# A change to a kernel

A Trainium2 kernel in raw Bass. Each change is traced through the code before it is run; then its result is given, and at the end why.

## The inputs

From the reference program:

~~~python
kernel_name = 'mk_perceiver_d1_seqx_r2_a2e981'
~~~

The reference program's inputs, by name, type and shape:

~~~text
x: float32 [2, 128, 2048]
ctx_4096: float32 [2, 2048, 2048]
L0_xattn_x1_scale: float32 [1]
L0_xattn_x1_zp: float32 [1]
L0_xattn_x2_scale: float32 [1]
L0_xattn_x2_zp: float32 [1]
L0_attn_attn_qkvw: float32 [2048, 6144]
L0_attn_attn_qkvb: float32 [6144]
L0_attn_attn_ow: float32 [2048, 2048]
L0_attn_attn_ob: float32 [2048]
L0_ffn_W_base: float32 [2048, 2048]
L0_ffn_b_base: float32 [2048]
L0_ffn_W_router: float32 [8, 2048]
L0_ffn_A: float32 [8, 16, 2048]
L0_ffn_B: float32 [8, 2048, 16]
~~~

## The kernel

This version passes the check below. Parts that the changes do not touch are left out, as marked.

~~~python
import concourse.bass as bass
from concourse import mybir
from contextlib import ExitStack
B, T, D = 2, 128, 2048
P = 128
HEADS, HD = 32, 64
EXPERTS, RANK = 8, 16
LORA_SCALING = 32.0 / RANK
EPS = 1e-5
KT = D // P
COLS = 512
CH = D // COLS
PIECES = 4
KP = KT // PIECES
PIECE = KP * COLS
GROUPS = HEADS * HD // COLS
TILES = COLS // P
AW = EXPERTS * RANK + EXPERTS
SCALE = HD ** -0.5
ROUND = 1.5 * 2.0 ** 23
QMAX, QMID = 255.0, 128.0
CTX_PIECES = B * CH * PIECES
CTX_SLOTS = 2 * PIECES
OW0 = 3 * GROUPS
BASE0 = OW0 + CH
LORA = BASE0 + 1
def perceiver_layer(nc, x_in, ctx_pieces, quant_in, qkv_pieces, qk_bias_in, v_bias_in, ow_pieces, ob_in,
                    base_pieces, base_bias_in, aw_pieces, expert_b_in, out):
    fp32, f32r, bf16, u32 = mybir.dt.float32, mybir.dt.float32r, mybir.dt.bfloat16, mybir.dt.uint32
    ALU = mybir.AluOpType
    ACT = mybir.ActivationFunctionType
    AX = mybir.AxisListType
    ctx = ExitStack()
    with ctx:
        def sb(name, shape, dt=fp32):
            return ctx.enter_context(nc.sbuf_tensor(name, shape, dt))
        def sem(name):
            return ctx.enter_context(nc.semaphore(name))
        x = sb("x", [P, B, D])
        xT_hi = sb("xT_hi", [P, KT, B * T], f32r)
        xT_lo = sb("xT_lo", [P, KT, B * T], f32r)
        attT_hi = sb("attT_hi", [P, KT, B * T], f32r)
        attT_lo = sb("attT_lo", [P, KT, B * T], f32r)
        raw = sb("raw", [P, PIECES, PIECE])
        hwT_hi, hwT_lo = (attT_lo[:, i, :] for i in range(2))
        expert_b_hi, expert_b_lo = (attT_hi[:, i * KT // 2:(i + 1) * KT // 2, :].rearrange("p k t -> p (k t)")
                                    for i in range(2))
        with nc.sbuf_tensor("ctx_raw", [P, CTX_SLOTS, PIECE], fp32) as ctx_raw:
# ... lines 49 to 51 left out
        group = sb("group", [P, 3, 1024])
        qT = group[:, 0, :].rearrange("p (t n) -> p t n", t=TILES)
        kT = group[:, 1, :].rearrange("p (t n) -> p t n", t=TILES)
        v = group[:, 2, :].rearrange("p (b n) -> p b n", b=B)
        xn = group[:, 0:2, :].rearrange("p a n -> p (a n)")
# ... lines 57 to 60 left out
        xqT = soft[:, :, :].rearrange("p a n -> p (a n)").bitcast(bf16).rearrange(
            "p (b k t) -> p b k t", b=B, k=KT)
        h_part = soft[:, 0, :]
        h = soft[:, 1, :]
# ... lines 65 to 71 left out
        ones_bf = sb("ones_bf", [P, P], bf16)
        qk_bias = sb("qk_bias", [P, 2 * KT])
        quant = sb("quant", [P, 4])
        inv_s1, inv_s2, off1, off2, s12, col_scale, off12 = (sb(n, [P, 1]) for n in (
# ... lines 76 to 80 left out
        var_eps, root, inv_root, better, rstd, xq_scale, xq_bias = (sb(n, [P, B]) for n in (
            "var_eps", "root", "inv_root", "better", "rstd", "xq_scale", "xq_bias"))
        row_max, neg_max, exp_sum, inv_sum = (sb(n, [P, 4, TILES]) for n in (
            "row_max", "neg_max", "exp_sum", "inv_sum"))
        expert_ids = sb("expert_ids", [P, EXPERTS])
# ... lines 86 to 91 left out
        top2_weight = sb("top2_weight", [P, B, 2])
        ps = ctx.enter_context(nc.psum_tensor("ps", [P, 8, COLS], fp32))
        SET_A, SET_B = 0, 2
        SCORES, PROBST, ATT = 4, 6, 7
        x_in_done = [sem(f"x_in_done{b}") for b in range(B)]
        quant_in_done = sem("quant_in_done")
        qk_bias_done = sem("qk_bias_done")
        ctx_in = [sem(f"ctx_in{s}") for s in range(CTX_SLOTS)]
        weights_in = [sem(f"weights_in{j}") for j in range(PIECES)]
        row_in = [sem(f"row_in{i}") for i in range(2)]
        constants = sem("constants")
        ident_zero = sem("ident_zero")
        setup = sem("setup")
        quant_ready = sem("quant_ready")
        root_arg, root_done = sem("root_arg"), sem("root_done")
        xq_affine = sem("xq_affine")
        xq_scaled = sem("xq_scaled")
        xq_ready = sem("xq_ready")
        xq_summed = sem("xq_summed")
        xq_turned = sem("xq_turned")
        xqT_ready = sem("xqT_ready")
        ctx_scaled = sem("ctx_scaled")
        ctx_rounded = sem("ctx_rounded")
        ctx_quantised = sem("ctx_quantised")
        ctx_used = sem("ctx_used")
        col_ready = sem("col_ready")
        x0_stats = sem("x0_stats")
        col_added = sem("col_added")
        x1_ready = sem("x1_ready")
        x1_stats = sem("x1_stats")
        normalised = sem("normalised")
        xn_turned = sem("xn_turned")
        xT_hi_ready = sem("xT_hi_ready")
        xT_ready = sem("xT_ready")
        w_hi_ready = sem("w_hi_ready")
        w_ready = sem("w_ready")
        w_used = sem("w_used")
        m0_done = sem("m0_done")
        qk_stored = sem("qk_stored")
        k0_stored = sem("k0_stored")
        v_stored = sem("v_stored")
        scored = sem("scored")
        max_ready, neg_max_ready = sem("max_ready"), sem("neg_max_ready")
        exp_ready = sem("exp_ready")
        inv_sum_ready = sem("inv_sum_ready")
        probs_ready = sem("probs_ready")
        probs_turned = sem("probs_turned")
        probsT_ready = sem("probsT_ready")
        att_done = sem("att_done")
        att_hi_ready = sem("att_hi_ready")
        att_ready = sem("att_ready")
        bias_added = sem("bias_added")
        x2_ready = sem("x2_ready")
        x2_stats = sem("x2_stats")
        h_part_ready = sem("h_part_ready")
        h_ready = sem("h_ready")
        route_exps = sem("route_exps")
        route_arg = sem("route_arg")
        hw_ready = sem("hw_ready")
        hw_turned = sem("hw_turned")
        hwT_ready = sem("hwT_ready")
        expert_b_hi_ready = sem("expert_b_hi_ready")
        expert_b_ready = sem("expert_b_ready")
        out_summed = sem("out_summed")
        out_ready = sem("out_ready")
        stored = sem("stored")
        block = ctx.enter_context(nc.Block())
        def ctx_slot(c, j):
            return c % 2 * PIECES + j
        def ctx_bank(n):
            return SET_A if n % 2 else SET_B
        def columns(n):
            return bass.ds(n * COLS, COLS)
        @block.sync
        def _(sp):
            sp.dma_start(quant[:, :], quant_in.partition_broadcast(P)).then_inc(quant_in_done, 16)
            sp.dma_start(x[:, 0, :], x_in[0, :, :]).then_inc(x_in_done[0], 16)
            def ctx_piece(c, slot):
                sp.dma_start(ctx_raw[:, slot, :], ctx_pieces[c, slot % PIECES, :, :]).then_inc(ctx_in[slot], 16)
# ... lines 171 to 173 left out
            for slot in range(PIECES, CTX_SLOTS):
                ctx_piece(1, slot)
            sp.dma_start(qk_bias[:, :], qk_bias_in).then_inc(qk_bias_done, 16)
            with sp.Fori(1, B * CH // 2) as pair:
                for slot in range(CTX_SLOTS):
                    sp.wait_ge(ctx_rounded, (pair - 1) * CTX_SLOTS + slot + 1)
                    ctx_piece(2 * pair + slot // PIECES, slot)
            def weight_piece(source, c, w, j):
                sp.wait_ge(w_ready, (w - 1) * PIECES + j + 1)
                width = source.shape[-1]
                sp.dma_start(raw[:, j, 0:width], source[c, j, :, :]).then_inc(weights_in[j], 16)
# ... lines 185 to 206 left out
        def _(pool):
# ... lines 208 to 217 left out
            for b in range(B):
                for n in range(CH):
                    pool.wait_ge(col_ready, b * CH + n + 1)
                    pool.tensor_tensor(col_term[:, :], col_term[:, :], x[:, b, columns(n)], ALU.add)\
                        .then_inc(col_added, 1)
            pool.wait_ge(ctx_used, CTX_PIECES)
# ... lines 224 to 226 left out
            for b in range(B):
                pool.wait_ge(normalised, b + 1)
                pool.tensor_tensor(x[:, b, :], x[:, b, :], rows[:, 1, :], ALU.add).then_inc(bias_added, 1)
            pool.wait_ge(bias_added, B)
            pool.dma_start(expert_b, expert_b_in).then_inc(row_in[1], 16)
# ... lines 232 to 234 left out
            for b in range(B):
                pool.wait_ge(normalised, B + b + 1)
                pool.tensor_tensor(x[:, b, :], x[:, b, :], rows[:, 0, :], ALU.add).then_inc(bias_added, 1)
        @block.scalar
        def _(act):
            def ln_root(k, b):
                act.wait_ge(root_arg, k)
                act.activation(root[:, b:b + 1], var_eps[:, b:b + 1], ACT.Sqrt).then_inc(root_done, 1)
            def xq_scale_shift(b):
                act.wait_ge(xq_affine, b + 1)
                if b:
                    act.wait_ge(xq_summed, b)
                act.activation(xn, x[:, b, :], ACT.Identity, scale=xq_scale[:, b:b + 1],
                               bias=xq_bias[:, b:b + 1]).then_inc(xq_scaled, 1)
            def xq_sums(b):
                act.wait_ge(xq_ready, b + 1)
                act.activation(xn, xq, ACT.Copy, accum_out=row_sum[:, b:b + 1]).then_inc(xq_summed, 1)
            def xq_copies(b):
                for i in range(2):
                    act.wait_ge(xq_turned, 2 * b + i + 1)
                    act.activation(xqT[:, b, 8 * i:8 * i + 8, :].rearrange("p k t -> p (k t)"),
                                   ps[:, 4 + 2 * b + i, :].bitcast(bf16), ACT.Copy).then_inc(xqT_ready, 1)
            def ctx_scale(c, j):
                part = ctx_raw[:, ctx_slot(c, j), :]
                act.wait_ge(ctx_in[ctx_slot(c, j)], 16 * (c // 2 + 1))
                act.activation(part, part, ACT.Identity, scale=inv_s2[:, 0:1],
                               bias=quant[:, 3:4]).then_inc(ctx_scaled, 1)
            def ctx_columns(b, n):
                c = b * CH + n
                act.wait_ge(ctx_used, PIECES * (c + 1))
                if not (b == 0 and isinstance(n, int) and n == 0):
                    act.wait_ge(x1_ready, c)
                act.activation(col_term[:, :], ps[:, ctx_bank(n) + 1, :], ACT.Identity, scale=col_scale[:, 0:1],
                               bias=row_term[:, b:b + 1]).then_inc(col_ready, 1)
            def xT_round(k, b, tiles=range(4)):
                for i in tiles:
                    act.wait_ge(xn_turned, k + i + 1)
                    act.activation(xT_hi[:, 4 * i:4 * i + 4, b * T:(b + 1) * T],
                                   ps[:, 4 + i, :].rearrange("p (k t) -> p k t", k=4), ACT.Copy)\
                       .then_inc(xT_hi_ready, 1)
            def ctx_scales(first, last):
                for p in range(first, last + 1):
                    ctx_scale(p // PIECES, p % PIECES)
            act.wait_ge(quant_ready, 1)
# ... lines 279 to 285 left out
            ln_root(2, 1)
            act.wait_ge(quant_ready, 2)
            ctx_columns(0, 0)
            ctx_scales(8, 8)
            xq_scale_shift(1)
            ctx_scales(9, 11)
            ctx_columns(0, 1)
            xq_sums(1)
            ctx_scales(12, 15)
            ctx_columns(0, 2)
            ctx_scales(16, 17)
            xq_copies(1)
            ctx_scales(18, 19)
            ctx_columns(0, 3)
            ctx_scales(20, 22)
            ln_root(3, 0)
            act.wait_ge(quant_ready, 3)
            ctx_scales(23, 23)
            ctx_columns(1, 0)
            ctx_scales(24, 26)
            xT_round(0, 0, range(0, 2))
            ctx_scales(27, 27)
            xT_round(0, 0, range(2, 4))
            ctx_columns(1, 1)
            ctx_scales(28, 30)
            ctx_columns(1, 2)
            ctx_scales(31, 31)
            def split(w, j, used=None, width=PIECE):
                act.wait_ge(weights_in[j], 16 * (w + 1))
                if used is not None:
                    act.wait_ge(w_used, used)
                if width == PIECE:
                    dst, src = w_hi[:, j, :], raw[:, j, :]
                else:
                    dst = w_hi[:, j, 0:2 * width].rearrange("p (k c) -> p k c", k=KP)[:, :, 0:AW]
                    src = raw[:, j, 0:width].rearrange("p (k c) -> p k c", k=KP)
                act.activation(dst, src, ACT.Copy).then_inc(w_hi_ready, 1)
            def split_next(w, j):
                split(w + 1, j, PIECES * w + j + 1)
            def store_qk(which, g, w, guard=None, tiles=range(TILES)):
                act.wait_ge(w_used, PIECES * (w + 1))
                if guard is not None:
                    act.wait_ge(*guard)
                dst, first = (qT, SET_A) if which == 0 else (kT, SET_B)
                for t in tiles:
                    ins = act.activation(dst[:, t, :], ps[:, first + t // 2, 256 * (t % 2):256 * (t % 2) + 256],
                                         ACT.Identity, bias=qk_bias[:, bass.ds(which * KT + g * TILES + t, 1)])
                ins.then_inc(qk_stored, 1)
            def exps(g, q):
                act.wait_ge(neg_max_ready, 4 * g + q + 1)
                if q >= 2:
                    act.wait_ge(probs_turned, 4 * g + q - 1)
                for t in range(TILES):
                    ins = act.activation(probs[:, q % 2, t * T:(t + 1) * T],
                                         ps[:, SCORES + q % 2, t * T:(t + 1) * T], ACT.Exp, scale=SCALE,
                                         bias=neg_max[:, q, t:t + 1], accum_out=exp_sum[:, q, t:t + 1])
                ins.then_inc(exp_ready, 1)
            def copy_probsT(g, q):
                act.wait_ge(probs_turned, 4 * g + q + 1)
                if q >= 2:
                    act.wait_ge(att_done, 2 * g + 1)
                act.activation(probsT[:, q % 2, :], ps[:, PROBST, :], ACT.Copy).then_inc(probsT_ready, 1)
            def att_round(g, b):
                act.wait_ge(att_done, 2 * g + b + 1)
                act.activation(attT_hi[:, bass.ds(g * TILES, TILES), b * T:(b + 1) * T],
                               ps[:, ATT, :].rearrange("p (t n) -> p t n", t=TILES), ACT.Copy)\
                   .then_inc(att_hi_ready, 1)
            act.wait_ge(ctx_rounded, CTX_PIECES - PIECES)
            split(0, 0)
            split(0, 1)
            ctx_columns(1, CH - 1)
            split(0, 2)
            ln_root(4, 1)
            split(0, 3)
            xT_round(4, 1)
            act.wait_ge(qk_bias_done, 16)
            for j in range(PIECES):
                split_next(0, j)
            for j in range(PIECES - 1):
                split_next(1, j)
            store_qk(0, 0, 1, (xn_turned, 8))
            split_next(1, 3)
            for j in range(PIECES - 1):
                split_next(2, j)
            store_qk(1, 0, 2, tiles=range(0, 2))
            split_next(2, 3)
            def attention_1(g, w):
                exps(g, 0)
                exps(g, 1)
                split_next(w, 0)
                copy_probsT(g, 0)
                split_next(w, 1)
                copy_probsT(g, 1)
                exps(g, 2)
                exps(g, 3)
                split_next(w, 2)
                att_round(g, 0)
                copy_probsT(g, 2)
            with act.Fori(1, GROUPS) as g:
                wq = 3 * g
                attention_1(g - 1, wq)
                store_qk(0, g, wq, (scored, 4 * g))
                split_next(wq, 3)
                copy_probsT(g - 1, 3)
                split_next(wq + 1, 0)
                att_round(g - 1, 1)
                split_next(wq + 1, 1)
                split_next(wq + 1, 2)
                store_qk(1, g, wq + 1)
                split_next(wq + 1, 3)
                for j in range(PIECES):
                    split_next(wq + 2, j)
            attention_1(GROUPS - 1, OW0)
            copy_probsT(GROUPS - 1, 3)
            att_round(GROUPS - 1, 1)
            split(OW0 + 1, 3, PIECES * OW0 + 6)
            for w in (OW0 + 1, OW0 + 2):
                for j in range(PIECES):
                    split_next(w, j)
            ln_root(5, 0)
            split_next(OW0 + 3, 0)
            split_next(OW0 + 3, 1)
            xT_round(8, 0)
            split_next(OW0 + 3, 2)
# ... lines 410 to 414 left out
            for j in range(PIECES):
                split(LORA, j, PIECES * BASE0 + j + 1, width=KP * AW)
            for j in range(PIECES):
                split_next(LORA, j)
            act.wait_ge(w_used, PIECES * (LORA + 1))
            for b in range(B):
                act.activation(h_part[:, b * AW:(b + 1) * AW], ps[:, 4 + b, AW:2 * AW], ACT.Copy)\
                   .then_inc(h_part_ready, 1)
            for b in range(B):
                act.wait_ge(route_arg, b + 1)
                act.activation(route_exp[:, b, :], h[:, b * AW + P:(b + 1) * AW], ACT.Exp,
                               bias=route_max[:, b:b + 1], accum_out=route_sum[:, b:b + 1])\
                   .then_inc(route_exps, 1)
            for w in (LORA + 1, LORA + 2):
# ... lines 429 to 431 left out
        def _(dve):
            steps = [0]
            def step(ins):
                steps[0] += 1
                ins.then_inc(setup, 1)
                dve.wait_ge(setup, steps[0])
            def ln_start(k, b):
                step(dve.bn_aggr(mean_var[:, b, :], stats[:, b, :, :].rearrange("p c s -> p (c s)")))
                dve.tensor_scalar(var_eps[:, b:b + 1], mean_var[:, b, 1:2], EPS, None, ALU.add)\
                   .then_inc(root_arg, 1)
            def ln_finish(k, b):
                dve.wait_ge(root_done, k)
                s = slice(b, b + 1)
                step(dve.reciprocal(inv_root[:, s], root[:, s]))
                step(dve.tensor_scalar(better[:, s], var_eps[:, s], inv_root[:, s], root[:, s], ALU.mult, ALU.add))
                step(dve.tensor_scalar(better[:, s], better[:, s], 0.5, None, ALU.mult))
                step(dve.reciprocal(rstd[:, s], better[:, s]))
            def normalise(b):
                dve.tensor_scalar(xn, x[:, b, :], mean_var[:, b, 0:1], rstd[:, b:b + 1], ALU.subtract, ALU.mult)\
                   .then_inc(normalised, 1)
            def quant_terms():
                dve.wait_ge(quant_in_done, 16)
                dve.reciprocal(inv_s1[:, :], quant[:, 0:1])
                dve.tensor_scalar(off1[:, :], quant[:, 1:2], -1.0, QMID, ALU.mult, ALU.add)
                dve.tensor_scalar(off2[:, :], quant[:, 3:4], -1.0, QMID, ALU.mult, ALU.add)
                step(dve.tensor_tensor(s12[:, :], quant[:, 0:1], quant[:, 2:3], ALU.mult))
                step(dve.tensor_tensor(off12[:, :], s12[:, :], off2[:, :], ALU.mult))
                dve.tensor_tensor(col_scale[:, :], s12[:, :], off1[:, :], ALU.mult)
                dve.reciprocal(inv_s2[:, :], quant[:, 2:3]).then_inc(quant_ready, 1)
            def to_integers(dst, a):
                return dve.tensor_scalar(dst, a, ROUND, ROUND + QMID, ALU.add, ALU.subtract)
            def cut(a):
                return dve.tensor_scalar(a, a, -QMID, QMAX - QMID, ALU.max, ALU.min)
            def ln1_stats(b, n):
                dve.bn_stats(stats[:, b, n, :], x[:, b, n * COLS:(n + 1) * COLS]).then_inc(x0_stats, 1)
            def ln1_start(b):
                dve.wait_ge(x0_stats, CH * (b + 1))
                ln_start(b + 1, b)
            def ln1_affine(b):
                ln_finish(b + 1, b)
                s = slice(b, b + 1)
                step(dve.tensor_scalar(xq_scale[:, s], rstd[:, s], inv_s1[:, 0:1], None, ALU.mult))
                step(dve.tensor_scalar(xq_bias[:, s], xq_scale[:, s], mean_var[:, b, 0:1], -1.0, ALU.mult, ALU.mult))
                dve.tensor_scalar(xq_bias[:, s], xq_bias[:, s], quant[:, 1:2], None, ALU.add).then_inc(xq_affine, 1)
            def ln1_quantise(b):
                dve.wait_ge(xq_scaled, b + 1)
                if b:
                    dve.wait_ge(xq_turned, 2)
                step(to_integers(xq, xn))
                cut(xq).then_inc(xq_ready, 1)
# ... lines 482 to 488 left out
            def ctx_cut(p):
                dve.wait_ge(ctx_rounded, p + 1)
                cut(ctx_q[:, p % PIECES, :]).then_inc(ctx_quantised, 1)
            def ctx_round(p):
                dve.wait_ge(ctx_scaled, p + 1)
                if p >= PIECES:
                    dve.wait_ge(ctx_used, p - PIECES + 1)
                to_integers(ctx_q[:, p % PIECES, :], ctx_raw[:, p % CTX_SLOTS, :]).then_inc(ctx_rounded, 1)
            def ctx_quantise(first, last):
                for p in range(first, last + 1):
                    ctx_round(p)
                    if p:
                        ctx_cut(p - 1)
            def x1_update(b, n):
                c = b * CH + n
                dve.wait_ge(col_added, c + 1)
                dve.scalar_tensor_tensor(out=x[:, b, columns(n)], in0=ps[:, ctx_bank(n), :], scalar=s12[:, 0:1],
                                         in1=col_term[:, :], op0=ALU.mult, op1=ALU.add).then_inc(x1_ready, 1)
                dve.wait_ge(x1_ready, c + 1)
                dve.bn_stats(stats[:, b, bass.ds(n, 1), :].rearrange("p a s -> p (a s)"), x[:, b, columns(n)])\
                   .then_inc(x1_stats, 1)
            def row_terms(b):
                dve.wait_ge(xq_summed, b + 1)
                step(dve.tensor_scalar(row_term[:, b:b + 1], off1[:, :], float(D), row_sum[:, b:b + 1],
                                       ALU.mult, ALU.add))
                dve.tensor_scalar(row_term[:, b:b + 1], row_term[:, b:b + 1], off12[:, 0:1], None,
                                  ALU.mult).then_inc(quant_ready, 1)
            def xT_rest(k, b, tiles=range(4)):
                for i in tiles:
                    dve.wait_ge(xT_hi_ready, k + i + 1)
                    part = xT_hi[:, 4 * i:4 * i + 4, b * T:(b + 1) * T].bitcast(fp32)
                    dve.tensor_tensor(xT_lo[:, 4 * i:4 * i + 4, b * T:(b + 1) * T],
                                      ps[:, 4 + i, :].rearrange("p (k t) -> p k t", k=4), part,
                                      ALU.subtract).then_inc(xT_ready, 1)
# ... lines 523 to 562 left out
            x1_update(1, 2)
            ctx_round(CTX_PIECES - 1)
            ctx_cut(CTX_PIECES - 1)
            def split(w, j, width=PIECE):
                dve.wait_ge(w_hi_ready, PIECES * w + j + 1)
                if width == PIECE:
                    dst, src, hi = w_lo[:, j, :], raw[:, j, :], w_hi[:, j, :].bitcast(fp32)
                else:
                    both = w_hi[:, j, 0:2 * width].rearrange("p (k c) -> p k c", k=KP)
                    dst, hi = both[:, :, AW:2 * AW], both[:, :, 0:AW].bitcast(fp32)
                    src = raw[:, j, 0:width].rearrange("p (k c) -> p k c", k=KP)
                dve.tensor_tensor(dst, src, hi, ALU.subtract).then_inc(w_ready, 1)
            split(0, 0)
            split(0, 1)
            x1_update(1, CH - 1)
            dve.wait_ge(x1_stats, 2 * CH)
            ln_start(4, 1)
            split(0, 2)
            ln_finish(4, 1)
            dve.wait_ge(xn_turned, 4)
            normalise(1)
            split(0, 3)
            xT_rest(4, 1)
            def store_v(g, w, bank):
                dve.wait_ge(w_used, PIECES * (w + 1))
                for b in range(B):
                    dve.tensor_tensor(v[:, b, :], ps[:, bank + b, :], rows[:, 0, columns(g)], ALU.add)\
                       .then_inc(v_stored, 1)
            dve.wait_ge(row_in[0], 16)
            for j in range(PIECES - 1):
                split(1, j)
            store_v(0, 0, SET_B)
            split(1, 3)
            for j in range(PIECES):
                split(2, j)
            for j in range(PIECES - 1):
                split(3, j)
            dve.wait_ge(qk_bias_done, 16)
            dve.wait_ge(w_used, PIECES * 3)
            for t in range(2, TILES):
                ins = dve.tensor_scalar(kT[:, t, :], ps[:, SET_B + t // 2, 256 * (t % 2):256 * (t % 2) + 256],
                                        qk_bias[:, KT + t:KT + t + 1], None, ALU.add)
            ins.then_inc(k0_stored, 1)
            def maxima(g, q):
                dve.wait_ge(scored, 4 * g + q + 1)
                dve.tensor_reduce(row_max[:, q, :], ps[:, SCORES + q % 2, :].rearrange("p (t n) -> p t n", t=TILES),
                                  AX.X, ALU.max).then_inc(max_ready, 1)
                dve.wait_ge(max_ready, 4 * g + q + 1)
                dve.tensor_scalar(neg_max[:, q, :], row_max[:, q, :], -SCALE, None, ALU.mult)\
                   .then_inc(neg_max_ready, 1)
            def divide_by_sums(g, q):
                dve.wait_ge(exp_ready, 4 * g + q + 1)
                dve.reciprocal(inv_sum[:, q, :], exp_sum[:, q, :]).then_inc(inv_sum_ready, 1)
                dve.wait_ge(inv_sum_ready, 4 * g + q + 1)
                for t in range(TILES):
                    part = probs[:, q % 2, t * T:(t + 1) * T]
                    ins = dve.tensor_scalar(part, part, inv_sum[:, q, t:t + 1], None, ALU.mult)
                ins.then_inc(probs_ready, 1)
            def att_rest(g, b):
                dve.wait_ge(att_hi_ready, 2 * g + b + 1)
                dve.tensor_tensor(attT_lo[:, bass.ds(g * TILES, TILES), b * T:(b + 1) * T],
                                  ps[:, ATT, :].rearrange("p (t n) -> p t n", t=TILES),
                                  attT_hi[:, bass.ds(g * TILES, TILES), b * T:(b + 1) * T].bitcast(fp32),
                                  ALU.subtract).then_inc(att_ready, 1)
            def attention_1(g, w):
                maxima(g, 0)
                maxima(g, 1)
                split(w, 3)
                divide_by_sums(g, 0)
                split(w + 1, 0)
                divide_by_sums(g, 1)
                split(w + 1, 1)
                maxima(g, 2)
                maxima(g, 3)
                divide_by_sums(g, 2)
                divide_by_sums(g, 3)
                split(w + 1, 2)
                att_rest(g, 0)
            with dve.Fori(1, GROUPS) as g:
                wq = 3 * g
                attention_1(g - 1, wq)
                split(wq + 1, 3)
# ... lines 645 to 648 left out
                for j in range(PIECES - 1):
                    split(wq + 3, j)
                store_v(g, wq + 2, SET_A)
            updates = [0]
            def x2_update(w, c, b, bank, used=None):
                dve.wait_ge(w_used, PIECES * (w + 1) if used is None else used)
                xc = x[:, b, c * COLS:(c + 1) * COLS]
                dve.tensor_tensor(xc, xc, ps[:, bank, :], ALU.add).then_inc(x2_ready, 1)
                updates[0] += 1
                dve.wait_ge(x2_ready, updates[0])
                dve.bn_stats(stats[:, b, c, :], xc).then_inc(x2_stats, 1)
# ... lines 660 to 663 left out
            for b in range(B):
                x2_update(OW0, 0, b, SET_B + b, used=PIECES * OW0 + 6)
            for j in range(PIECES - 1):
                split(OW0 + 2, j)
            for b in range(B):
                x2_update(OW0 + 1, 1, b, SET_A + b)
            split(OW0 + 2, 3)
            for j in range(PIECES - 1):
                split(OW0 + 3, j)
            for b in range(B):
                x2_update(OW0 + 2, 2, b, SET_B + b)
            split(OW0 + 3, 3)
            dve.wait_ge(m0_done, 1)
            x2_update(OW0 + 3, 3, 0, SET_A, used=PIECES * (OW0 + 3))
            dve.wait_ge(x2_stats, 2 * CH - 1)
            ln_start(5, 0)
# ... lines 680 to 683 left out
            xT_rest(8, 0)
            x2_update(OW0 + 3, 3, 1, SET_A + 1)
            dve.wait_ge(x2_stats, 2 * CH)
            ln_start(6, 1)
# ... lines 688 to 696 left out
            for j in range(PIECES):
                split(LORA, j, width=KP * AW)
            for j in range(PIECES):
                split(LORA + 1, j)
            for b in range(B):
                dve.wait_ge(h_part_ready, b + 1)
                dve.tensor_tensor(h[:, b * AW:(b + 1) * AW], ps[:, 4 + b, 0:AW], h_part[:, b * AW:(b + 1) * AW],
                                  ALU.add).then_inc(h_ready, 1)
            dve.wait_ge(h_ready, B)
            for b in range(B):
# ... lines 707 to 710 left out
            for b in range(B):
# ... lines 712 to 727 left out
                for e in range(EXPERTS):
                    part = h[:, b * AW + e * RANK:b * AW + (e + 1) * RANK]
                    ins = dve.tensor_scalar(part, part, combine[:, b, e:e + 1], None, ALU.mult)
                ins.then_inc(hw_ready, 1)
            split(LORA + 2, 0)
# ... lines 733 to 737 left out
            split(LORA + 2, 2)
            def out_update(c, bank):
                for b in range(B):
                    dve.wait_ge(out_summed, B * c + b + 1)
                    xc = x[:, b, c * COLS:(c + 1) * COLS]
                    dve.tensor_tensor(xc, xc, ps[:, bank + b, :], ALU.add).then_inc(out_ready, 1)
            dve.wait_ge(bias_added, 2 * B)
            out_update(0, SET_B)
            split(LORA + 2, 3)
            out_update(1, SET_A)
            for j in range(PIECES):
                split(LORA + 3, j)
            out_update(2, SET_B)
            out_update(3, SET_A)
        @block.tensor
        def _(pe):
            def ctx_chunk(b, n, bank0):
                c = b * CH + n
                for j in range(PIECES):
                    pe.wait_ge(ctx_quantised, PIECES * c + j + 1)
                    for k in range(KP):
                        kt = j * KP + k
                        moving = ctx_q[:, j, k * COLS:(k + 1) * COLS]
                        for lhsT, bank in ((xqT[:, b, kt, :], bank0), (ones_bf[:, :], bank0 + 1)):
                            ins = pe.matmul(ps[:, bass.ds(bank, 1), :].rearrange("p a n -> p (a n)"), lhsT, moving,
                                            start=kt == 0, stop=kt == KT - 1)
                    ins.then_inc(ctx_used, 1)
            def turn_xn(k, b):
                pe.wait_ge(normalised, k // 4 + 1)
                for i in range(4):
                    if k:
                        pe.wait_ge(xT_ready, k - 4 + i + 1)
                    for t in range(4):
                        kt = 4 * i + t
                        ins = pe.transpose(ps[:, 4 + i, t * P:(t + 1) * P], xn[:, kt * P:(kt + 1) * P], ident[:, :])
                    ins.then_inc(xn_turned, 1)
            def turn_xq(b):
                pe.wait_ge(xq_ready, b + 1)
                for i in range(2):
                    for t in range(8):
                        kt = 8 * i + t
                        ins = pe.transpose(ps[:, 4 + 2 * b + i, :].bitcast(bf16)[:, t * P:(t + 1) * P],
                                           xq[:, kt * P:(kt + 1) * P], ident_bf[:, :])
                    ins.then_inc(xq_turned, 1)
# ... lines 782 to 790 left out
            pe.wait_ge(xqT_ready, 4)
            with pe.Fori(0, 2) as n:
                pe.wait_ge(x1_ready, n + CH - 1)
                ctx_chunk(1, n, 2 - 2 * n)
            turn_xn(0, 0)
            with pe.Fori(2, CH) as n:
                pe.wait_ge(x1_ready, n + CH - 1)
                ctx_chunk(1, n, 6 - 2 * n)
            def tokens_piece(lhs_hi, lhs_lo, j, first_bank, batches, closes=True):
                for b in batches:
                    tok = slice(b * T, (b + 1) * T)
                    for k in range(KP):
                        kt = j * KP + k
                        cols = slice(k * COLS, (k + 1) * COLS)
                        for n, (a, w) in enumerate(((lhs_hi, w_hi), (lhs_hi, w_lo), (lhs_lo, w_hi))):
                            ins = pe.matmul(ps[:, first_bank + b, :], a[:, kt, tok], w[:, j, cols],
                                            start=kt == 0 and n == 0,
                                            stop=closes and kt == KT - 1 and n == 2)
                return ins
            def piece_ready(w, j):
                pe.wait_ge(w_ready, PIECES * w + j + 1)
            def tokens_chunk(lhs_hi, lhs_lo, w, bank):
                for j in range(PIECES):
                    piece_ready(w, j)
                    tokens_piece(lhs_hi, lhs_lo, j, bank, range(B)).then_inc(w_used, 1)
            def features_product(j, k, t, bank):
                kt = j * KP + k
                cols = slice(k * COLS + t * P, k * COLS + (t + 1) * P)
                for n, (wp, a) in enumerate(((w_hi, xT_hi), (w_hi, xT_lo), (w_lo, xT_hi))):
                    ins = pe.matmul(ps[:, bank + t // 2, 256 * (t % 2):256 * (t % 2) + 256],
                                    wp[:, j, cols], a[:, kt, :], start=kt == 0 and n == 0 and t % 2 == 0,
                                    stop=kt == KT - 1 and n == 2, skip_group_check=True)
                return ins
            def features_piece(w, j, bank):
                piece_ready(w, j)
                for k in range(KP):
                    for t in range(TILES):
                        ins = features_product(j, k, t, bank)
                ins.then_inc(w_used, 1)
            def features_first(w, bank, g):
                piece_ready(w, 0)
                for pair in range(B):
                    pe.wait_ge(v_stored, B * (g - 1) + pair + 1)
                    for k in range(KP):
                        for t in (2 * pair, 2 * pair + 1):
                            ins = features_product(0, k, t, bank)
                ins.then_inc(w_used, 1)
            pe.wait_ge(x1_ready, 2 * CH - 1)
            pe.wait_ge(xT_ready, 4)
            for j in range(PIECES):
                piece_ready(0, j)
                tokens_piece(xT_hi, xT_lo, j, SET_B, (0,))
                if j == 2:
                    turn_xn(4, 1)
            pe.wait_ge(xT_ready, 8)
            for j in range(PIECES):
                tokens_piece(xT_hi, xT_lo, j, SET_B, (1,)).then_inc(w_used, 1)
            pe.wait_ge(x1_ready, 2 * CH)
            for j in range(PIECES):
                features_piece(1, j, SET_A)
            pe.wait_ge(v_stored, B)
            for j in range(PIECES):
                features_piece(2, j, SET_B)
            def scores(g, b):
                if b:
                    pe.wait_ge(exp_ready, 4 * g + 2)
                tok = slice(b * T, (b + 1) * T)
                for t in range(TILES):
                    for odd in range(2):
                        r = slice(HD * odd, HD * (odd + 1))
                        ins = pe.matmul(ps[:, SCORES + odd, t * T:(t + 1) * T], qT[r, t, tok], kT[r, t, tok],
                                        start=True, stop=True)
                ins.then_inc(scored, 2)
            def turn_probs(g, q):
                pe.wait_ge(probs_ready, 4 * g + q + 1)
                if q:
                    pe.wait_ge(probsT_ready, 4 * g + q)
                for t in range(TILES):
                    ins = pe.transpose(ps[:, PROBST, t * T:(t + 1) * T], probs[:, q % 2, t * T:(t + 1) * T],
                                       ident[:, :])
                ins.then_inc(probs_turned, 1)
            def attend(g, b):
                pe.wait_ge(probsT_ready, 4 * g + 2 * b + 2)
                pe.wait_ge(v_stored, B * (g + 1))
                if b:
                    pe.wait_ge(att_ready, 2 * g + b)
                for t in range(TILES):
                    for odd in range(2):
                        head = 2 * t + odd
                        ins = pe.matmul(ps[HD * odd:HD * (odd + 1), ATT, t * T:(t + 1) * T],
                                        v[:, b, head * HD:(head + 1) * HD], probsT[:, odd, t * T:(t + 1) * T],
                                        start=True, stop=True)
                ins.then_inc(att_done, 1)
            pe.wait_ge(k0_stored, 1)
            with pe.Fori(1, GROUPS) as g:
                wq = 3 * g
                last = g - 1
                pe.wait_ge(qk_stored, 2 * g)
                scores(last, 0)
                features_first(wq, SET_A, g)
                turn_probs(last, 0)
                features_piece(wq, 1, SET_A)
                turn_probs(last, 1)
                scores(last, 1)
                features_piece(wq, 2, SET_A)
                attend(last, 0)
                turn_probs(last, 2)
                features_piece(wq, 3, SET_A)
                turn_probs(last, 3)
                features_piece(wq + 1, 0, SET_B)
                attend(last, 1)
                for j in range(1, PIECES):
                    features_piece(wq + 1, j, SET_B)
                pe.wait_ge(qk_stored, 2 * g + 1)
                tokens_chunk(xT_hi, xT_lo, wq + 2, SET_A)
            def ow_piece(w, j, bank, batches=range(B)):
                piece_ready(w, j)
                return tokens_piece(attT_hi, attT_lo, j, bank, batches)
            last = GROUPS - 1
            pe.wait_ge(qk_stored, 2 * GROUPS)
            scores(last, 0)
            pe.wait_ge(att_ready, 2 * last)
            ow_piece(OW0, 0, SET_B).then_inc(w_used, 1)
            turn_probs(last, 0)
            ow_piece(OW0, 1, SET_B).then_inc(w_used, 1)
            turn_probs(last, 1)
            scores(last, 1)
            ow_piece(OW0, 2, SET_B).then_inc(w_used, 1)
            attend(last, 0)
            turn_probs(last, 2)
            ow_piece(OW0 + 1, 0, SET_A).then_inc(w_used, 1)
            turn_probs(last, 3)
            pe.wait_ge(att_ready, 2 * last + 1)
            ow_piece(OW0, 3, SET_B, (0,))
            attend(last, 1)
            ow_piece(OW0 + 1, 1, SET_A).then_inc(w_used, 1)
            pe.wait_ge(att_ready, 2 * last + 2)
            ow_piece(OW0, 3, SET_B, (1,)).then_inc(w_used, 1)
            ow_piece(OW0 + 1, 2, SET_A).then_inc(w_used, 1)
            ow_piece(OW0 + 1, 3, SET_A).then_inc(w_used, 1)
            pe.wait_ge(x2_ready, 2)
            tokens_chunk(attT_hi, attT_lo, OW0 + 2, SET_B)
            pe.wait_ge(x2_ready, 4)
            for j in range(PIECES):
                ins = ow_piece(OW0 + 3, j, SET_A, (0,))
            ins.then_inc(m0_done, 1)
            for j in range(PIECES):
                tokens_piece(attT_hi, attT_lo, j, SET_A, (1,)).then_inc(w_used, 1)
                if j == 2:
                    turn_xn(8, 0)
            pe.wait_ge(x2_ready, 6)
            pe.wait_ge(xT_ready, 12)
            for j in range(PIECES):
                piece_ready(BASE0, j)
                tokens_piece(xT_hi, xT_lo, j, SET_B, (0,), closes=False)
                if j == 2:
                    turn_xn(12, 1)
            pe.wait_ge(xT_ready, 16)
            for j in range(PIECES):
                tokens_piece(xT_hi, xT_lo, j, SET_B, (1,), closes=False).then_inc(w_used, 1)
            for j in range(PIECES):
                piece_ready(LORA, j)
                for b in range(B):
                    for k in range(KP):
                        kt = j * KP + k
                        for n, a in enumerate((xT_hi, xT_lo)):
                            ins = pe.matmul(ps[:, 4 + b, 0:2 * AW], a[:, kt, b * T:(b + 1) * T],
                                            w_hi[:, j, k * 2 * AW:(k + 1) * 2 * AW],
                                            start=kt == 0 and n == 0, stop=kt == KT - 1 and n == 1)
                ins.then_inc(w_used, 1)
            def base_chunk(c, bank, pieces=range(PIECES)):
                for j in pieces:
                    piece_ready(LORA + c, j)
                    tokens_piece(xT_hi, xT_lo, j, bank, range(B), closes=False).then_inc(w_used, 1)
            def add_lora(c, bank, batches=range(B)):
                for b in batches:
                    tok = slice(b * T, (b + 1) * T)
                    for n, (a, w) in enumerate(((hwT_hi, expert_b_hi), (hwT_hi, expert_b_lo), (hwT_lo, expert_b_hi))):
                        ins = pe.matmul(ps[:, bank + b, :], a[:, tok], w[:, c * COLS:(c + 1) * COLS],
                                        start=False, stop=n == 2)
                    ins.then_inc(out_summed, 1)
# ... lines 972 to 991 left out
def _in_pieces(w, chunks):
    n = w.shape[1] // chunks
    return w.reshape(PIECES, KP, P, chunks, n).transpose(3, 0, 2, 1, 4).reshape(chunks, PIECES, P, KP * n)
def kernel(x, ctx_4096, L0_xattn_x1_scale, L0_xattn_x1_zp, L0_xattn_x2_scale, L0_xattn_x2_zp, L0_attn_attn_qkvw,
# ... lines 996 to 1022 left out
    args = [nc.dram_tensor(n, t.shape, mybir.dt.from_np(t.dtype), kind="ExternalInput").ap()
            for n, t in arrays.items()]
    out = nc.dram_tensor("out", (B, T, D), mybir.dt.float32, kind="ExternalOutput").ap()
# ... lines 1026 to 1029 left out
~~~

## The check

Each version is built for the chip and then run in the instruction-level simulator with its race detector on. The run must end, and the outputs must be finite and agree with the reference within bounds. A version can fail by a data race, a semaphore race, a deadlock, NaN or inf, wrong values, a read of memory that it has not written, or a refusal by the build. The simulator fills memory that was never written with NaN and refuses most reads of bytes that still belong to an earlier tile.

## Change 1, to the kernel above

~~~diff
--- before.py
+++ after.py
@@ -128,6 +128,7 @@
         w_used = sem("w_used")
         m0_done = sem("m0_done")
         qk_stored = sem("qk_stored")
+        k0_pair = sem("k0_pair")
         k0_stored = sem("k0_stored")
         v_stored = sem("v_stored")
         scored = sem("scored")
@@ -322,14 +323,16 @@
                 act.activation(dst, src, ACT.Copy).then_inc(w_hi_ready, 1)
             def split_next(w, j):
                 split(w + 1, j, PIECES * w + j + 1)
-            def store_qk(which, g, w, guard=None, tiles=range(TILES)):
+            def store_tile(which, g, t):
+                dst, first = (qT, SET_A) if which == 0 else (kT, SET_B)
+                return act.activation(dst[:, t, :], ps[:, first + t // 2, 256 * (t % 2):256 * (t % 2) + 256],
+                                      ACT.Identity, bias=qk_bias[:, bass.ds(which * KT + g * TILES + t, 1)])
+            def store_qk(which, g, w, guard=None):
                 act.wait_ge(w_used, PIECES * (w + 1))
                 if guard is not None:
                     act.wait_ge(*guard)
-                dst, first = (qT, SET_A) if which == 0 else (kT, SET_B)
-                for t in tiles:
-                    ins = act.activation(dst[:, t, :], ps[:, first + t // 2, 256 * (t % 2):256 * (t % 2) + 256],
-                                         ACT.Identity, bias=qk_bias[:, bass.ds(which * KT + g * TILES + t, 1)])
+                for t in range(TILES):
+                    ins = store_tile(which, g, t)
                 ins.then_inc(qk_stored, 1)
             def exps(g, q):
                 act.wait_ge(neg_max_ready, 4 * g + q + 1)
@@ -367,7 +370,11 @@
             split_next(1, 3)
             for j in range(PIECES - 1):
                 split_next(2, j)
-            store_qk(1, 0, 2, tiles=range(0, 2))
+            act.wait_ge(k0_pair, 1)
+            store_tile(1, 0, 0)
+            store_tile(1, 0, 1)
+            act.wait_ge(w_used, PIECES * 3)
+            store_tile(1, 0, 2).then_inc(qk_stored, 1)
             split_next(2, 3)
             def attention_1(g, w):
                 exps(g, 0)
@@ -599,10 +606,8 @@
                 split(3, j)
             dve.wait_ge(qk_bias_done, 16)
             dve.wait_ge(w_used, PIECES * 3)
-            for t in range(2, TILES):
-                ins = dve.tensor_scalar(kT[:, t, :], ps[:, SET_B + t // 2, 256 * (t % 2):256 * (t % 2) + 256],
-                                        qk_bias[:, KT + t:KT + t + 1], None, ALU.add)
-            ins.then_inc(k0_stored, 1)
+            dve.tensor_scalar(kT[:, 3, :], ps[:, SET_B + 1, 256:512], qk_bias[:, KT + 3:KT + 4], None, ALU.add)\
+               .then_inc(k0_stored, 1)
             def maxima(g, q):
                 dve.wait_ge(scored, 4 * g + q + 1)
                 dve.tensor_reduce(row_max[:, q, :], ps[:, SCORES + q % 2, :].rearrange("p (t n) -> p t n", t=TILES),
@@ -827,13 +832,16 @@
                     for t in range(TILES):
                         ins = features_product(j, k, t, bank)
                 ins.then_inc(w_used, 1)
+            def features_pair(pair, j, bank):
+                for k in range(KP):
+                    for t in (2 * pair, 2 * pair + 1):
+                        ins = features_product(j, k, t, bank)
+                return ins
             def features_first(w, bank, g):
                 piece_ready(w, 0)
                 for pair in range(B):
                     pe.wait_ge(v_stored, B * (g - 1) + pair + 1)
-                    for k in range(KP):
-                        for t in (2 * pair, 2 * pair + 1):
-                            ins = features_product(0, k, t, bank)
+                    ins = features_pair(pair, 0, bank)
                 ins.then_inc(w_used, 1)
             pe.wait_ge(x1_ready, 2 * CH - 1)
             pe.wait_ge(xT_ready, 4)
@@ -849,8 +857,11 @@
             for j in range(PIECES):
                 features_piece(1, j, SET_A)
             pe.wait_ge(v_stored, B)
-            for j in range(PIECES):
+            for j in range(PIECES - 1):
                 features_piece(2, j, SET_B)
+            piece_ready(2, PIECES - 1)
+            features_pair(0, PIECES - 1, SET_B).then_inc(k0_pair, 1)
+            features_pair(1, PIECES - 1, SET_B).then_inc(w_used, 1)
             def scores(g, b):
                 if b:
                     pe.wait_ge(exp_ready, 4 * g + 2)
~~~

### Trace

1. The diff, hunk by hunk.
- Hunk 1 adds the semaphore `k0_pair`.
- Hunk 2 factors `store_tile(which, g, t)` out of `store_qk` and drops the `tiles` argument. It touches `qT`, `kT`, banks 0 to 3, `qk_bias`, `qk_stored`.
- Hunk 3 (ScalarE) replaces the first K store by: wait `k0_pair >= 1`, tiles 0 and 1, wait `w_used >= 12`, tile 2 with the `qk_stored` increment.
- Hunk 4 (VectorE) stores only tile 3, from `ps[:, SET_B + 1, 256:512]`, and increments `k0_stored`.
- Hunk 5 factors `features_pair(pair, j, bank)` out of `features_first`.
- Hunk 6 (TensorE) splits piece 3 of weight 2 into pair 0 (increments `k0_pair`) and pair 1 (increments `w_used`).

2. The refactored `store_qk`. The source is still `ps[:, first + t // 2, 256 * (t % 2):256 * (t % 2) + 256]`, and the bias index is still `which * KT + g * TILES + t`. The remaining calls are `store_qk(0, 0, 1, (xn_turned, 8))`, `store_qk(0, g, wq, (scored, 4 * g))` and `store_qk(1, g, wq + 1)`. All three used the full four tiles before. For g = 7, which = 1, t = 3 the index is 16 + 28 + 3 = 47 if `g * TILES` reaches 28, while `qk_bias` has 2 * KT = 32 columns. GROUPS is 32 * 64 // 512 = 4, so g stops at 3 and the largest index is 16 + 12 + 3 = 31, inside the tensor.

3. The refactored `features_first`. `features_pair(pair, 0, bank)` emits k = 0..3 and t in (2·pair, 2·pair + 1), the same matmuls in the same order, and the last one still carries `w_used`. Nothing changes in the loop over g = 1..3.

4. Counting `w_used`. Weight 0 gives 4 increments (the batch-1 `tokens_piece` loop), weight 1 gives 4, so the value is 8. Pieces 0, 1, 2 of weight 2 give 9, 10, 11. `features_pair(1, PIECES - 1, SET_B).then_inc(w_used, 1)` gives 12 = PIECES * 3. The total is as before, and 12 still sits on the last matmul that reads `w_hi[:, 3, :]` and `w_lo[:, 3, :]`. `split_next(2, 3)` waits for `w_used >= 4*2 + 3 + 1 = 12` before it overwrites `w_hi[:, 3, :]`. The Trainium skill, "TensorE: Matmul & The Clock Gate", states that matmuls start and end in program order, so that one increment also covers the pair-0 matmuls.

5. Accumulation flags in the reordered piece. With j = 3, kt runs 12..15, so `start` (which needs `kt == 0`) is false throughout. Each tile still receives its twelve products of this piece in the order k, then n. Pair 0 writes bank 2 + 0 = 2 (t = 0, 1), pair 1 writes bank 3 (t = 2, 3). `stop` falls at kt = 15, n = 2 for each tile. The sums per tile are formed in the same order, so the values do not move.

6. Can the new wait close a cycle? ScalarE reaches `act.wait_ge(k0_pair, 1)` after `split_next(2, 0..2)`, which wait for `w_used` 9, 10, 11. TensorE needs `piece_ready(2, 3)`, that is `w_ready >= 12`. That comes from VectorE's `split(2, 3)`, which waits for `w_hi_ready >= 12`, raised by ScalarE's `split_next(1, 3)`, issued earlier on ScalarE. `k0_pair` is therefore reachable. It has one increment and one wait, at value 1, so no second increment can meet that wait.

7. Tiles 0 and 1 on ScalarE, read early. They read bank 2 after `k0_pair`, which is attached to the last pair-0 matmul (kt = 15, t = 1, n = 2). All writes into bank 2 for weight 2 precede it. Meanwhile TensorE writes pair 1 into bank 3, a different bank. VectorE's earlier read of banks 2 and 3 in `store_v(0, 0, SET_B)` is ordered by `pe.wait_ge(v_stored, B)` ahead of weight 2, hence ahead of `k0_pair`. The destination `kT` is `group[:, 1, :]`, which overlaps `xn`; its last reader is `turn_xn(4, 1)`, and ScalarE has already passed `(xn_turned, 8)` in the Q store. `act.wait_ge(qk_bias_done, 16)` precedes the bias reads. The early reads are covered.

8. Who releases `kT` and bank 2 afterwards? Tiles 0 and 1 carry no increment; tile 2 carries `qk_stored`, bringing it to 2. TensorE waits for `k0_stored >= 1` and then `qk_stored >= 2 * g` = 2 at g = 1 before `scores(0, 0)`. An increment on the last of several activations is the form `store_qk` already relies on. Counts for g = 2 and 3 (4 and 6, with 5 and 7 for the Q stores) are untouched, since hunk 3 still increments exactly once. The next TensorE write to banks 2 and 3 is `features_piece(wq + 1, 0, SET_B)`, behind both waits.

9. Tile 2 on ScalarE against tile 3 on VectorE. `store_tile(1, 0, 2)` reads `ps[:, 2 + 2 // 2, 0:256]`, that is bank 3, columns 0..255, all 128 partitions. VectorE reads `ps[:, SET_B + 1, 256:512]`, bank 3, columns 256..511, all 128 partitions. Before the change ScalarE held bank 2 (tiles 0, 1) and VectorE held bank 3 (tiles 2, 3). Does anything now order the two reads of bank 3?
- ScalarE's read is preceded by `act.wait_ge(w_used, PIECES * 3)`. The last VectorE events it knows of come through TensorE: `w_ready >= 12` and `v_stored >= 2`, both earlier in VectorE's stream than the tile-3 store.
- VectorE's read is preceded by `split(3, 0..2)`, `dve.wait_ge(qk_bias_done, 16)` and `dve.wait_ge(w_used, PIECES * 3)`. `split(3, 2)` waits for `w_hi_ready >= 15`, raised by ScalarE's `split_next(2, 2)`, which comes before all three K tiles. VectorE does not wait on `qk_stored` here.
- `k0_stored` is waited on by TensorE only.
Both reads are released by the same event, `w_used` reaching 12, and neither waits on the other.

10. Is a read against a read in disjoint columns a fault? The Trainium skill, "PSUM — Partial Sum Buffer", states that any two of TensorE, ScalarE and VectorE on one bank and quadrant at once raise a collision error, that this includes a ScalarE read beside a VectorE read, and that disjoint columns of the bank do not help. Both instructions cover all four quadrants of bank 3. The pair in step 9 is thus an unordered cross-engine access to one bank, present on every schedule because no semaphore edge exists in either direction.

11. Remaining places. The operand `kT[:, 3, :]` is 256 fp32 wide (1024 / 4), matching 256 PSUM columns; bias column KT + 3 = 19 equals the old t = 3 index. Tiles 0, 1, 2, 3 of `kT` are all still written before `scores(0, 0)`. One more semaphore and no new tensor are added. Parts of the kernel are left out; the lines that decide step 9 are all printed.

12. Weighing. Counts, flags, values and the early bank-2 reads hold, and no cycle was found. The one fault is the unordered ScalarE and VectorE reads of bank 3 after `w_used` reaches 12. The race detector should report it as a PSUM bank conflict at the first K store; a pass would need the detector to ignore read-against-read in one bank.

Verdict before the run: it fails with a data race (chance of passing: 9 in 100).

### Result

The version failed with a data race.

~~~text
PsumBankConflict: PSUM bank conflict (core 0): Activation READ(ps) and the earlier DVE READ(ps) both use PSUM bank 3, partitions 0-31, and nothing orders them: the earlier instruction is DVE instruction #161 and engine Activation is only synchronized with DVE instructions through #157.
Prior Instruction I-1272 : DVE TensorScalarPtr wait:S[w_used]>=12 out=[dt.float32@group_set+1792:[[3072, 128], [1, 256]]] in=[dt.float32@ps_set+1792:[[4096, 128], [1, 256]], dt.float32@qk_bias_set+19:[[32, 128], [1, 1]]] op0=AluOpType.add reverse0=False op1=AluOpType.bypass reverse1=False apply_transpose=False is_tensor_scalar_addr=False is_scalar_tensor_tensor=False is_tensor_tensor_scan=False negate_second_output=False  update:S[k0_stored]++1
Current Instruction I-548 : ACT Activation wait:S[w_used]>=12 out=[dt.float32@group_set+1536:[[3072, 128], [1, 256]]] in=[dt.float32@ps_set+1536:[[4096, 128], [1, 256]], dt.float32@qk_bias_set+18:[[32, 128], [1, 1]], 1, 0] func=ActivationFunctionType.Identity  update:S[qk_stored]++1
~~~

## Trying a fix

Step 9 found it: Activation I-548 (tile 2) and DVE I-1272 (tile 3) both read bank 3 after `w_used` reaches 12, with Activation synchronised only through DVE #157, not #161. One edge is needed; making VectorE wait for `qk_stored >= 2` keeps the new split.

~~~diff
--- before.py
+++ after.py
@@ -607,4 +607,5 @@
             dve.wait_ge(qk_bias_done, 16)
             dve.wait_ge(w_used, PIECES * 3)
+            dve.wait_ge(qk_stored, 2)
             dve.tensor_scalar(kT[:, 3, :], ps[:, SET_B + 1, 256:512], qk_bias[:, KT + 3:KT + 4], None, ALU.add)\
                .then_inc(k0_stored, 1)
~~~

The Q store makes `qk_stored` 1 and tile 2 makes it 2, so tile 3 reads bank 3 only after ScalarE's read completes. ScalarE needs only pieces that VectorE split earlier, so no cycle is expected. The third increment follows `scored >= 4`, which needs `k0_stored`, so it comes after the new wait. The remaining risk is a fault hidden behind the first, around the early reads of bank 2; it looks small. Chance of passing: 94 in 100.

The patched version passed the check.

The run confirms that one edge, from tile 2's increment to VectorE's tile-3 read, is enough for the check; the patched version was not run on a chip. It cures the fault. It gives up the overlap of the tile-2 and tile-3 stores, and keeps the early reads of bank 2. A wait on `k0_stored` before `store_tile(1, 0, 2)` would be another place to order the pair.

## Why change 1 failed

The deciding rule comes from the Trainium skill, "PSUM — Partial Sum Buffer": two engines on one bank and quadrant at once collide, read against read and disjoint columns included. Before the change both engines also started on the same count, but each had a bank to itself, so no edge was needed. On a chip, overlapping reads would raise the collision error and could return wrong K values, by the same page (not run).

The trace in hindsight. Step 9 decided it, with the rule in step 10. The "16 + 28 + 3 = 47" for g = 7 in step 2 is only a supposed case, which the same step rules out, since GROUPS is 4. The result settles step 12's doubt: the detector does report read against read in one bank. The patched version keeps the `k0_pair` wait and the early bank-2 reads, which supports steps 6 and 7 in the simulator only. Step 9's "waited on by TensorE only" holds for the printed lines of the failing version; parts are left out. The trace named no second fault, and the run showed none.

To carry over. When PSUM evacuation work moves between ScalarE and VectorE, compute the bank of every tile read and check that the accesses of two engines to one bank and quadrant are ordered by semaphores, directly or through a third engine. A common wait on TensorE does not order them, even for reads of disjoint columns.
